# A change to a kernel

A Trainium2 kernel in Tile for eight cores. Each change is traced through the code before it is run; then its result is given, and at the end why.

## The inputs

From the reference program:

~~~python
kernel_name = 'mk_flamingo_gated_d1_seqx_r8_b95adf'
~~~

The reference program's inputs, by name, type and shape, before any split over the cores:

~~~text
x: bfloat16 [8, 128, 256]
ctx_2048: bfloat16 [8, 128, 256]
g_xattn: bfloat16 [1]
g_ffn: bfloat16 [1]
L0_xattn_ssm_kernel: bfloat16 [16, 256]
L0_xattn_D: bfloat16 [16]
L0_ffn_w_gate_up: bfloat16 [2048, 256]
L0_ffn_w_proj: bfloat16 [256, 1024]
~~~

## The kernel

This version passes the check below.

~~~python
import concourse.bass as bass
import concourse.tile as tile
from concourse import mybir
AX = ("core_a", "core_b", "hbm")
F32 = mybir.dt.float32
BF = mybir.dt.bfloat16
U16 = mybir.dt.uint16
ALU = mybir.AluOpType
ACTF = mybir.ActivationFunctionType
ENG = mybir.EngineType
GROUPS = [list(range(8))]
PIECES = [(0, 2), (2, 4), (4, 6), (6, 8)]
def input_shard_spec():
    return {
        "x": (None, AX, None),
        "ctx_2048": (None, AX, None),
        "L0_xattn_ssm_kernel": (AX, None),
        "L0_xattn_D": (AX,),
        "L0_ffn_w_gate_up": (AX, None),
        "L0_ffn_w_proj": (None, AX),
    }
def sub_ap(t, ap):
    return bass.AP(t.tensor, t.offset, [list(t.ap[0])] + [list(a) for a in ap])
def kernel(tc, ins, outs):
    nc = tc.nc
    V, A, PE, G, SP = nc.vector, nc.scalar, nc.tensor, nc.gpsimd, nc.sync
    x, ctx = ins["x"], ins["ctx_2048"]
    ker, dvec = ins["L0_xattn_ssm_kernel"], ins["L0_xattn_D"]
    wgu, wp = ins["L0_ffn_w_gate_up"], ins["L0_ffn_w_proj"]
    out = outs[0]
    with (
        tc.sbuf_pool(name="sb", bufs=1) as sb,
        tc.psum_pool(name="ps", bufs=1) as ps,
        tc.manual_schedule(engines={ENG.DVE, ENG.Activation, ENG.PE, ENG.Pool, ENG.SP}),
    ):
        C = sb.tile([128, 256], BF, name="C")
        X = sb.tile([128, 256], BF, name="X")
        WA = sb.tile([128, 8, 64], BF, name="WA")
        WB = sb.tile([128, 4, 64], BF, name="WB")
        Tl = sb.tile([128, 2, 128], BF, name="Tl")
        Td = sb.tile([128, 2, 128], BF, name="Td")
        gx = sb.tile([128, 1], BF, name="gx")
        gf = sb.tile([128, 1], BF, name="gf")
        dt_ = sb.tile([2, 1], BF, name="dt_")
        ones = sb.tile([128, 256], BF, name="ones")
        half = sb.tile([128, 1], F32, name="half")
        kpad = sb.tile([2, 384], BF, name="kpad")
        E = sb.tile([128, 256], BF, name="E")
        I = sb.tile([128, 128], BF, name="I")
        Zd = sb.tile([128, 128], BF, name="Zd")
        Zo = sb.tile([128, 128], BF, name="Zo")
        V.memset(ones[:], 1.0)
        V.memset(kpad[:, 0:128], 0.0)
        SP.dma_start(out=C[:], in_=ctx[:, :, :].rearrange("b c l -> (b c) l"))
        A.dma_start(out=X[:], in_=x[:, :, :].rearrange("b c l -> (b c) l"))
        SP.dma_start(
            out=WA[:].rearrange("p (t g) e -> p t (g e)", t=2), in_=wgu[:, :].rearrange("(t p) d -> p t d", t=2)
        )
        A.preload_act_table_set("silu_and_others")
        G.dma_start(out=kpad[:, 128:384], in_=ker[:, :])
        G.dma_start(out=dt_[:], in_=dvec[:].unsqueeze(1))
        k_ = ker[:, :]
        SP.dma_start(out=Tl[:], in_=bass.AP(k_.tensor, k_.offset + 1, [[1, 128], [256, 2], [1, 128]]))
        SP.dma_start(out=gx[:], in_=ins["g_xattn"][:].unsqueeze(0).partition_broadcast(128))
        SP.dma_start(
            out=WB[:].rearrange("p (t g) e -> p t (g e)", t=2), in_=wp[:, :].rearrange("(t p) d -> p t d", t=2)
        )
        V.memset(half[:], -0.5)
        V.memset(Zo[:], 1.0 / 256)
        G.affine_select(
            out=E[:], in_=ones[:], pattern=[[-8, 2], [-16, 8], [0, 2], [-1, 8]],
            compare_op=ALU.is_equal, fill=0.0, base=0, channel_multiplier=1,
        )
        G.affine_select(
            out=I[:], in_=ones[:, 0:128], pattern=[[-1, 128]],
            compare_op=ALU.is_equal, fill=0.0, base=0, channel_multiplier=1,
        )
        G.tensor_scalar(Zd[:], I[:], -1.0, 1.0 / 256, ALU.mult, ALU.add)
        mineA = [sb.tile([128, 2, 128], BF, name=f"mineA{t}") for t in range(2)]
        everyA = [sb.tile([128, 8, 2, 128], BF, name=f"everyA{t}") for t in range(2)]
        mineB = sb.tile([128, 256], BF, name="mineB")
        everyB = sb.tile([128, 8, 256], BF, name="everyB")
        fin = sb.tile([128, 256], BF, name="fin")
        allo = [sb.tile([128, b1 - b0, 256], BF, name=f"allo{b0}") for b0, b1 in PIECES]
        col = tc.collective(replica_groups=GROUPS, shared_outs=[everyA[0][:], everyA[1][:], everyB[:], *(a[:] for a in allo)], sems=3 + len(PIECES))
        cc = col.__enter__()
        warm = ps.tile([128, 256], F32, name="warm", tag="b3")
        def spin(n):
            for _ in range(n):
                PE.matmul(warm[:], ones[:, 0:128], ones[:], start=True, stop=True)
        kps = [ps.tile([128, 256], F32, name=f"kps{t}", tag=["k", "w"][t]) for t in range(2)]
        kx = [sb.tile([128, 256], BF, name=f"kx{t}") for t in range(2)]
        kv = [sb.tile([128, 16, 64], BF, name=f"kv{t}") for t in range(2)]
        Cr = sb.tile([128, 2, 128], BF, name="Cr")
        V.tensor_copy(Cr[:], sub_ap(C[:, 127:], [[128, 2], [-1, 128]]))
        spin(8)
        for t in range(2):
            PE.matmul(kps[t][:], Cr[:, t, :], E[:], start=True, stop=True)
        spin(8)
        for t in range(2):
            A.copy(kx[t][:], kps[t][:])
        def make_kv(t, eng, lo=0, n=16):
            eng.tensor_tensor(
                sub_ap(kv[t][:, lo:, :], [[64, n], [8, 8], [1, 8]]),
                sub_ap(kx[t][:, lo * 16:], [[16, n], [1, 8], [1, 8]]),
                sub_ap(kx[t][:, lo * 16:], [[16, n], [0, 8], [1, 8]]),
                ALU.mult,
            )
        class Quant:
            def __init__(self, W, n, tag):
                self.W, self.n = W, n
                self.asum = sb.tile([128, n], F32, name="asum" + tag)
                self.sc = sb.tile([128, n, 2], BF, name="sc" + tag)
                self.hs = sb.tile([128, n, 2], BF, name="hs" + tag)
                self.aw = sb.tile([128, n, 64], BF, name="aw" + tag)
                self.sg = sb.tile([128, n, 64], BF, name="sg" + tag)
                self.mk = sb.tile([128, n, 64], BF, name="mk" + tag)
                self.wq = sb.tile([128, n, 64], BF, name="wq" + tag)
            def v4(self, t, g):
                return t[:, g, :].rearrange("p n (a b) -> p n a b", b=2)
            def pair(self, t, g):
                return sub_ap(t[:, g, :], [[2, g.stop - g.start], [0, 32], [1, 2]])
            def reduce(self):
                V.tensor_reduce(self.asum[:], self.W[:], mybir.AxisListType.X, ALU.add, apply_absolute_value=True)
            def sign(self):
                A.activation(self.sg[:], self.W[:], ACTF.Sign)
            def scale(self, eng):
                eng.tensor_scalar(
                    self.sc[:], sub_ap(self.asum[:], [[1, self.n], [0, 2]]), 1.0 / 64, 1e-8, ALU.mult, ALU.max
                )
            def halfscale(self, eng):
                eng.tensor_scalar(self.hs[:], self.sc[:], 0.5, None, ALU.mult)
            def absolute(self):
                A.activation(self.aw[:], self.W[:], ACTF.Abs)
            def signed(self, lo, hi, eng):
                g = slice(lo, hi)
                eng.tensor_tensor(self.v4(self.sg, g), self.v4(self.sg, g), self.pair(self.sc, g), ALU.mult)
            def mask(self, lo, hi):
                g = slice(lo, hi)
                V.tensor_tensor(self.v4(self.mk, g), self.v4(self.aw, g), self.pair(self.hs, g), ALU.is_gt)
            def finish(self, lo, hi):
                g = slice(lo, hi)
                V.tensor_tensor(self.wq[:, g, :], self.mk[:, g, :], self.sg[:, g, :], ALU.mult)
                return self.wq[:, g, :].rearrange("p g e -> p (g e)")
        qa, qb = Quant(WA, 8, "A"), Quant(WB, 4, "B")
        st = sb.tile([128, 6], F32, name="st")
        mv = sb.tile([128, 2], F32, name="mv")
        ve = sb.tile([128, 1], F32, name="ve")
        rs = sb.tile([128, 1], F32, name="rs")
        Er = sb.tile([128, 256], BF, name="Er")
        Xc = sb.tile([128, 256], BF, name="Xc")
        th = sb.tile([128, 2], F32, name="th")
        V.bn_stats(st[:], X[:])
        V.bn_aggr(mv[:], st[:])
        V.tensor_tensor(kpad[:, 128:129], kpad[:, 128:129], dt_[:], ALU.add)
        for h in range(2):
            SP.dma_start(
                out=Td[:, h, :], in_=bass.AP(kpad[:].tensor, kpad[h:h + 1, 1:].offset, [[384, 1], [1, 128], [1, 128]])
            )
        SP.dma_start(out=gf[:], in_=ins["g_ffn"][:].unsqueeze(0).partition_broadcast(128))
        V.tensor_scalar(ve[:], mv[:, 1:2], 1e-5, None, ALU.add)
        G.tensor_tensor(rs[:], ve[:], half[:], ALU.pow)
        make_kv(1, G, 0, 8)
        make_kv(1, G, 8, 8)
        A.activation(Xc[:], X[:], ACTF.Identity, bias=mv[:, 0:1], scale=-1.0)
        A.activation(th[:, 0:1], gx[:], ACTF.Tanh, scale=-1.0)
        qa.reduce()
        qa.sign()
        qa.absolute()
        qa.scale(V)
        V.tensor_scalar(Er[:], E[:], rs[:], th[:, 0:1], ALU.mult, ALU.mult)
        make_kv(0, V)
        qa.halfscale(V)
        qa.signed(0, 8, V)
        qa.mask(0, 4)
        qa.mask(4, 8)
        wqA0 = qa.finish(0, 4)
        P = [sb.tile([128, 8, 8, 2, 8], BF, name=f"P{lt}") for lt in range(2)]
        y = [[ps.tile([128, 512], F32, name=f"y{lt}{h}", tag=f"b{lt * 2 + h}") for h in range(2)] for lt in range(2)]
        ys = [sb.tile([128, 512], BF, name=f"ys{lt}") for lt in range(2)]
        def kvh(t, h):
            return kv[t][:, h * 8:(h + 1) * 8, :].rearrange("p b e -> p (b e)")
        qps = ps.tile([128, 2, 256], F32, name="qps", tag="k")
        qx = sb.tile([128, 2, 256], BF, name="qx")
        xcv = [ps.tile([128, 132], F32, name=f"xc{t}", tag=f"xc{t}") for t in range(2)]
        xc = [t_[:, 0:128] for t_ in xcv]
        def ship(t, w):
            wt = ps.tile([128, 256], BF, name=f"wtA{t}", tag="wk"[t])
            for k in range(2):
                PE.transpose(wt[:, k * 128:(k + 1) * 128], w[:, k * 128:(k + 1) * 128], I[:])
            A.copy(mineA[t][:].rearrange("p k f -> p (k f)"), wt[:])
            return cc.remote_dma_broadcast_einops(
                everyA[t][:].rearrange("p r k f -> p r (k f)"), mineA[t][:].rearrange("p k f -> p (k f)"),
                remote_sem=cc.sems[t], repeat="R p f -> S p R f",
            )
        for t in range(2):
            PE.matmul(qps[:, t, :], Xc[:, t * 128:(t + 1) * 128], Er[:], start=True, stop=True)
        A.copy(qx[:, 0, :], qps[:, 0, :])
        A.copy(qx[:, 1, :], qps[:, 1, :])
        qb.sign()
        qb.absolute()
        A.activation(th[:, 1:2], gf[:], ACTF.Tanh)
        PE.matmul(y[1][0][:], Tl[:, 0, :], kvh(0, 0), start=True, stop=False)
        PE.matmul(y[1][1][:], Tl[:, 1, :], kvh(0, 1), start=True, stop=False)
        PE.matmul(y[0][0][:], Td[:, 0, :], kvh(0, 0), start=True, stop=True)
        PE.matmul(y[1][0][:], Td[:, 0, :], kvh(1, 0), start=False, stop=True)
        PE.matmul(y[0][1][:], Td[:, 1, :], kvh(0, 1), start=True, stop=True)
        incA = [ship(0, wqA0)]
        A.copy(ys[0][:], y[0][1][:])
        PE.matmul(y[1][1][:], Td[:, 1, :], kvh(1, 1), start=False, stop=True)
        A.copy(ys[1][:], y[1][1][:])
        G.tensor_scalar(th[:, 1:2], th[:, 1:2], 32.0, None, ALU.mult)
        for t in range(2):
            PE.matmul(xc[t][:], Xc[:, t * 128:(t + 1) * 128], I[:], start=True, stop=False)
        for lt, h, s0, s1 in ((0, 0, 0, 4), (0, 0, 4, 8), (1, 0, 0, 8), (0, 1, 0, 8), (1, 1, 0, 4), (1, 1, 4, 8)):
            yy = y[lt][0] if h == 0 else ys[lt]
            V.tensor_tensor(
                P[lt][:, s0:s1, :, h, :].rearrange("p s b j -> p b s j"),
                sub_ap(yy[:, s0 * 8:], [[64, 8], [8, s1 - s0], [1, 8]]),
                sub_ap(qx[:, lt, h * 128 + s0:], [[16, 8], [1, s1 - s0], [1, 8]]),
                ALU.mult,
            )
            for s in range(s0, s1):
                for t in range(2):
                    PE.matmul(
                        sub_ap(xc[t][:, h * 8:], [[16, 8], [1, 8]]),
                        (Zd if t == lt else Zo)[:], P[lt][:, s, :, h, :],
                        start=False, stop=(lt == 1 and h == 1 and s == 7),
                    )
            if lt == 1 and h == 0:
                incA.append(ship(1, qa.finish(4, 8)))
        yT = [sb.tile([128, 128], BF, name=f"yT{t}") for t in range(2)]
        sq = [sb.tile([128, 128], BF, name=f"sq{t}") for t in range(2)]
        qb.reduce()
        qb.scale(V)
        qb.signed(0, 4, V)
        A.activation(sq[0][:], xc[0][:], ACTF.Square)
        V.tensor_scalar(yT[1][:], xc[1][:], -1.0, None, ALU.mult)
        qb.halfscale(V)
        A.activation(yT[0][:], xc[0][:], ACTF.Copy, scale=-1.0)
        V.tensor_tensor(sq[1][:], yT[1][:], yT[1][:], ALU.mult)
        qb.mask(0, 4)
        xn = ps.tile([128, 256], F32, name="xn", tag="k")
        xs = sb.tile([128, 256], F32, name="xs")
        def natural(lt, lo, hi):
            ncol = slice(lt * 128, (lt + 1) * 128)
            for s in range(lo, hi):
                if s < 0:
                    PE.matmul(xn[:, ncol], I[:], X[:, ncol], start=True, stop=False)
                else:
                    PE.matmul(
                        xn[:, ncol], P[lt][:, s, :, :, :].rearrange("p b h j -> p (b h j)"), I[:],
                        start=False, stop=(s == 7),
                    )
        natural(0, -1, 7)
        for t in range(2):
            cc.wait_inc(cc.sems[t], incA[t], acquire=[everyA[t][:]])
        var = ps.tile([128, 1], F32, name="var", tag="b3")
        ve2 = sb.tile([128, 1], F32, name="ve2")
        rs2 = sb.tile([128, 1], F32, name="rs2")
        gu = [[ps.tile([128, 512], F32, name=f"gu{hf}{up}", tag=f"b{hf * 2 + up}") for up in range(2)] for hf in range(2)]
        def gate_up(hf, up, ks=(1, 0)):
            for k in ks:
                PE.matmul(
                    gu[hf][up][:], yT[k][:], everyA[hf][:, up * 4:up * 4 + 4, k, :],
                    start=(k == 1), stop=(k == 0),
                )
        gate_up(0, 0, (1,))
        for t in range(2):
            PE.matmul(var[:], sq[t][:], ones[:, 0:1], start=(t == 0), stop=(t == 1))
        V.tensor_scalar(ve2[:], var[:], 1.0 / 256, 1e-5, ALU.mult, ALU.add)
        G.tensor_tensor(rs2[:], ve2[:], half[:], ALU.pow)
        wqB = qb.finish(0, 4)
        gate_up(0, 0, (0,))
        wtB = ps.tile([128, 256], BF, name="wtB", tag="w")
        for t in range(2):
            PE.transpose(wtB[:, t * 128:t * 128 + 128], wqB[:, t * 128:t * 128 + 128], I[:])
        A.activation(mineB[:], wtB[:], ACTF.Identity, scale=th[:, 1:2])
        incB = cc.remote_dma_broadcast_einops(everyB[:], mineB[:], remote_sem=cc.sems[2], repeat="R p f -> S p R f")
        gate_up(0, 1)
        gate_up(1, 0)
        gate_up(1, 1)
        cc.wait_inc(cc.sems[2], incB, acquire=[everyB[:]])
        sil = [sb.tile([128, 256], BF, name=f"sil{i}") for i in range(4)]
        hh = [sb.tile([128, 256], BF, name=f"hh{i}") for i in range(4)]
        hs = [sb.tile([128, 256], BF, name=f"hs{i}") for i in range(4)]
        ss = sb.tile([128, 4], F32, name="ss")
        sm = sb.tile([128, 3], F32, name="sm")
        hT = [sb.tile([128, 256], BF, name=f"hT{i}") for i in range(4)]
        hTp = [ps.tile([128, 256], BF, name=f"hTp{i}", tag=["xc0", "xc1", "b0", "xc0"][i]) for i in range(4)]
        o = ps.tile([128, 256], F32, name="o", tag="w")
        rr = sb.tile([128, 1], F32, name="rr")
        def part(t, i):
            return t[i // 2][:, (i % 2) * 256:(i % 2) * 256 + 256]
        def flip(i):
            for q in range(2):
                PE.transpose(hTp[i][:, q * 128:(q + 1) * 128], hh[i][:, q * 128:(q + 1) * 128], I[:])
        def proj(i):
            for q in range(2):
                PE.matmul(
                    o[:], hT[i][:, q * 128:(q + 1) * 128], everyB[:, 2 * (2 * (i % 2) + q) + i // 2, :],
                    start=(i == 0 and q == 0), stop=(i == 3 and q == 1),
                )
        def silu(i):
            A.activation(sil[i][:], part([g[0] for g in gu], i), ACTF.Silu, scale=rs2[:])
        def glu(i):
            V.tensor_tensor(hh[i][:], part([g[1] for g in gu], i), sil[i][:], ALU.mult)
        def squares_dve(i):
            V.scalar_tensor_tensor(hs[i][:], hh[i][:], 1.0, hh[i][:], ALU.mult, ALU.mult, accum_out=ss[:, i:i + 1])
        def squares_act(i):
            A.activation(hs[i][:], hh[i][:], ACTF.Square, accum_out=ss[:, i:i + 1])
        gm = ps.tile([128, 128], F32, name="gm", tag="b1")
        def gram(i):
            for q in range(2):
                hq = hT[i][:, q * 128:(q + 1) * 128]
                PE.matmul(gm[:], hq, hq, start=(i == 0 and q == 0), stop=(i == 1 and q == 1))
        for i in range(4):
            silu(i)
        V.tensor_scalar(sm[:, 0:1], ve2[:], 1024 * 1.1920929e-07, None, ALU.mult)
        glu(0)
        flip(0)
        natural(0, 7, 8)
        natural(1, -1, 1)
        glu(1)
        flip(1)
        natural(1, 1, 5)
        A.copy(hT[0][:], hTp[0][:])
        glu(2)
        flip(2)
        A.copy(hT[1][:], hTp[1][:])
        gram(0)
        natural(1, 5, 8)
        glu(3)
        gram(1)
        flip(3)
        squares_dve(3)
        squares_act(2)
        V.tensor_copy(hT[2][:], hTp[2][:])
        proj(0)
        proj(1)
        proj(2)
        A.copy(hT[3][:], hTp[3][:])
        proj(3)
        V.tensor_scalar(sm[:, 1:2], ss[:, 3:4], sm[:, 0:1], ss[:, 2:3], ALU.add, ALU.add)
        V.tensor_tensor_reduce(
            hs[0][:, 0:128], gm[:], I[:], 1.0, sm[:, 1:2], ALU.mult, ALU.add, sm[:, 2:3]
        )
        G.tensor_tensor(rr[:], sm[:, 2:3], half[:], ALU.pow)
        A.copy(xs[:], xn[:])
        V.scalar_tensor_tensor(fin[:], o[:], rr[:], xs[:], ALU.mult, ALU.add)
        incs = []
        for i, (b0, b1) in enumerate(PIECES):
            incs.append(cc.remote_dma_broadcast_einops(
                allo[i][:], fin[16 * b0:16 * b1, :], remote_sem=cc.sems[3 + i],
                repeat="R (b q) l -> S (R q) b l", sizes={"q": 16},
            ))
        for i in range(len(PIECES)):
            cc.wait_inc(cc.sems[3 + i], incs[i], acquire=[allo[i][:]])
        col.__exit__(None, None, None)
        for i, (b0, b1) in enumerate(PIECES):
            (SP if i % 2 == 0 else A).dma_start(out=out[b0:b1, :, :].rearrange("b p l -> p b l"), in_=allo[i][:])
~~~

## The check

Each version is built for the chip and then run in the instruction-level simulator with its race detector on. The run must end, and the outputs must be finite and agree with the reference within bounds. A version can fail by a data race, a semaphore race, a deadlock, NaN or inf, wrong values, a read of memory that it has not written, or a refusal by the build. The simulator fills memory that was never written with NaN and refuses most reads of bytes that still belong to an earlier tile. Tile gives a tile its slot at its first write; tiles of one tag take their slots in the order in which the code first writes them, while other ready work may be reordered; a deadlock over slots is found when the kernel is built.

## Change 1, to the kernel above

~~~diff
--- before.py
+++ after.py
@@ -135,9 +135,9 @@
             def signed(self, lo, hi, eng):
                 g = slice(lo, hi)
                 eng.tensor_tensor(self.v4(self.sg, g), self.v4(self.sg, g), self.pair(self.sc, g), ALU.mult)
-            def mask(self, lo, hi):
+            def mask(self, lo, hi, eng):
                 g = slice(lo, hi)
-                V.tensor_tensor(self.v4(self.mk, g), self.v4(self.aw, g), self.pair(self.hs, g), ALU.is_gt)
+                eng.tensor_tensor(self.v4(self.mk, g), self.v4(self.aw, g), self.pair(self.hs, g), ALU.is_gt)
             def finish(self, lo, hi):
                 g = slice(lo, hi)
                 V.tensor_tensor(self.wq[:, g, :], self.mk[:, g, :], self.sg[:, g, :], ALU.mult)
@@ -171,9 +171,10 @@
         V.tensor_scalar(Er[:], E[:], rs[:], th[:, 0:1], ALU.mult, ALU.mult)
         make_kv(0, V)
         qa.halfscale(V)
-        qa.signed(0, 8, V)
-        qa.mask(0, 4)
-        qa.mask(4, 8)
+        qa.signed(0, 4, V)
+        qa.mask(0, 4, V)
+        qa.signed(4, 8, G)
+        qb.reduce()
         wqA0 = qa.finish(0, 4)
         P = [sb.tile([128, 8, 8, 2, 8], BF, name=f"P{lt}") for lt in range(2)]
         y = [[ps.tile([128, 512], F32, name=f"y{lt}{h}", tag=f"b{lt * 2 + h}") for h in range(2)] for lt in range(2)]
@@ -210,6 +211,7 @@
         PE.matmul(y[1][1][:], Td[:, 1, :], kvh(1, 1), start=False, stop=True)
         A.copy(ys[1][:], y[1][1][:])
         G.tensor_scalar(th[:, 1:2], th[:, 1:2], 32.0, None, ALU.mult)
+        qa.mask(4, 8, G)
         for t in range(2):
             PE.matmul(xc[t][:], Xc[:, t * 128:(t + 1) * 128], I[:], start=True, stop=False)
         for lt, h, s0, s1 in ((0, 0, 0, 4), (0, 0, 4, 8), (1, 0, 0, 8), (0, 1, 0, 8), (1, 1, 0, 4), (1, 1, 4, 8)):
@@ -227,19 +229,26 @@
                         (Zd if t == lt else Zo)[:], P[lt][:, s, :, h, :],
                         start=False, stop=(lt == 1 and h == 1 and s == 7),
                     )
+            if lt == 0 and h == 0 and s1 == 8:
+                qb.scale(V)
+                qb.signed(0, 4, G)
             if lt == 1 and h == 0:
+                qb.halfscale(V)
+            if lt == 0 and h == 1:
                 incA.append(ship(1, qa.finish(4, 8)))
         yT = [sb.tile([128, 128], BF, name=f"yT{t}") for t in range(2)]
         sq = [sb.tile([128, 128], BF, name=f"sq{t}") for t in range(2)]
-        qb.reduce()
-        qb.scale(V)
-        qb.signed(0, 4, V)
+        qb.mask(0, 4, V)
+        wqB = qb.finish(0, 4)
+        wtB = ps.tile([128, 256], BF, name="wtB", tag="w")
+        for t in range(2):
+            PE.transpose(wtB[:, t * 128:t * 128 + 128], wqB[:, t * 128:t * 128 + 128], I[:])
         A.activation(sq[0][:], xc[0][:], ACTF.Square)
         V.tensor_scalar(yT[1][:], xc[1][:], -1.0, None, ALU.mult)
-        qb.halfscale(V)
         A.activation(yT[0][:], xc[0][:], ACTF.Copy, scale=-1.0)
         V.tensor_tensor(sq[1][:], yT[1][:], yT[1][:], ALU.mult)
-        qb.mask(0, 4)
+        A.activation(mineB[:], wtB[:], ACTF.Identity, scale=th[:, 1:2])
+        incB = cc.remote_dma_broadcast_einops(everyB[:], mineB[:], remote_sem=cc.sems[2], repeat="R p f -> S p R f")
         xn = ps.tile([128, 256], F32, name="xn", tag="k")
         xs = sb.tile([128, 256], F32, name="xs")
         def natural(lt, lo, hi):
@@ -270,13 +279,7 @@
             PE.matmul(var[:], sq[t][:], ones[:, 0:1], start=(t == 0), stop=(t == 1))
         V.tensor_scalar(ve2[:], var[:], 1.0 / 256, 1e-5, ALU.mult, ALU.add)
         G.tensor_tensor(rs2[:], ve2[:], half[:], ALU.pow)
-        wqB = qb.finish(0, 4)
         gate_up(0, 0, (0,))
-        wtB = ps.tile([128, 256], BF, name="wtB", tag="w")
-        for t in range(2):
-            PE.transpose(wtB[:, t * 128:t * 128 + 128], wqB[:, t * 128:t * 128 + 128], I[:])
-        A.activation(mineB[:], wtB[:], ACTF.Identity, scale=th[:, 1:2])
-        incB = cc.remote_dma_broadcast_einops(everyB[:], mineB[:], remote_sem=cc.sems[2], repeat="R p f -> S p R f")
         gate_up(0, 1)
         gate_up(1, 0)
         gate_up(1, 1)
@@ -285,7 +288,7 @@
         hh = [sb.tile([128, 256], BF, name=f"hh{i}") for i in range(4)]
         hs = [sb.tile([128, 256], BF, name=f"hs{i}") for i in range(4)]
         ss = sb.tile([128, 4], F32, name="ss")
-        sm = sb.tile([128, 3], F32, name="sm")
+        sm = sb.tile([128, 4], F32, name="sm")
         hT = [sb.tile([128, 256], BF, name=f"hT{i}") for i in range(4)]
         hTp = [ps.tile([128, 256], BF, name=f"hTp{i}", tag=["xc0", "xc1", "b0", "xc0"][i]) for i in range(4)]
         o = ps.tile([128, 256], F32, name="o", tag="w")
@@ -323,29 +326,27 @@
         natural(1, -1, 1)
         glu(1)
         flip(1)
-        natural(1, 1, 5)
+        natural(1, 1, 4)
         A.copy(hT[0][:], hTp[0][:])
         glu(2)
         flip(2)
         A.copy(hT[1][:], hTp[1][:])
         gram(0)
-        natural(1, 5, 8)
         glu(3)
+        flip(3)
         gram(1)
-        flip(3)
-        squares_dve(3)
+        V.tensor_tensor_reduce(hs[3][:], hh[3][:], hh[3][:], 1.0, sm[:, 0:1], ALU.mult, ALU.add, sm[:, 1:2])
         squares_act(2)
         V.tensor_copy(hT[2][:], hTp[2][:])
         proj(0)
         proj(1)
+        natural(1, 4, 8)
         proj(2)
         A.copy(hT[3][:], hTp[3][:])
         proj(3)
-        V.tensor_scalar(sm[:, 1:2], ss[:, 3:4], sm[:, 0:1], ss[:, 2:3], ALU.add, ALU.add)
-        V.tensor_tensor_reduce(
-            hs[0][:, 0:128], gm[:], I[:], 1.0, sm[:, 1:2], ALU.mult, ALU.add, sm[:, 2:3]
-        )
-        G.tensor_tensor(rr[:], sm[:, 2:3], half[:], ALU.pow)
+        V.tensor_tensor_reduce(hs[0][:, 0:128], gm[:], I[:], 1.0, sm[:, 1:2], ALU.mult, ALU.add, sm[:, 2:3])
+        V.tensor_tensor(sm[:, 3:4], sm[:, 2:3], ss[:, 2:3], ALU.add)
+        G.tensor_tensor(rr[:], sm[:, 3:4], half[:], ALU.pow)
         A.copy(xs[:], xn[:])
         V.scalar_tensor_tensor(fin[:], o[:], rr[:], xs[:], ALU.mult, ALU.add)
         incs = []
~~~

### Trace

1. The diff in order.
   - `mask` gains an `eng` argument (SBUF `mk`, `aw`, `hs`).
   - `qa.signed` splits into 0:4 on V and 4:8 on G. `qa.mask(4, 8)` moves to G, and `qb.reduce()` moves up.
   - `qa.mask(4, 8, G)` now stands after the `th` multiply by 32.
   - In the P loop, `qb.scale(V)` and `qb.signed(0, 4, G)` follow trip (0,0,4,8), `qb.halfscale(V)` follows (1,0), and `ship(1, ...)` follows (0,1).
   - After the loop, `finish`, `wtB` (tag w), `mineB` and `incB` (sems[2]) move ahead of `xn` (tag k).
   - `sm` grows from 3 to 4 columns. `natural(1, ...)` is cut at 4, `flip(3)` precedes `gram(1)`, and the sum of squares is regrouped.

2. Call sites of `mask`. All three now pass an engine: `qa.mask(0, 4, V)`, `qa.mask(4, 8, G)` and `qb.mask(0, 4, V)`. No call without `eng` remains in the printed code.

3. Are the G operands legal? `signed` and `mask` touch only `sg`, `sc`, `mk`, `aw` and `hs`, all from `sb.tile`, so no PSUM reaches GpSimd, which the Trainium skill's PSUM page forbids. Each pattern is the partition plus [n],[32],[2], with a stride of 0 in `pair`; `make_kv(1, G, ...)` already runs such a three-level broadcast there. `is_gt` as a `tensor_tensor` op on G is new. The skill does not list compare operations per engine. The printed code has G doing `mult` and `pow` this way and `affine_select` with `is_equal`. This remains a small open risk, with no line showing a refusal.

4. Can V and G clash in `qa.sg`? `finish(0, 4)` on V reads groups 0..3, bytes 0 to 511 of each partition. `signed(4, 8, G)` writes groups 4..7, bytes 512 to 1023, so they are disjoint. `sc` is written by `qa.scale(V)` before either reader, and `sg` by `qa.sign()` on A. `mk` splits the same way. `finish(4, 8)` reads `mk` and `sg` 4:8, both written by G earlier in the code, and these are ordinary tile dependencies from G to V.

5. Could that wait form a cycle?
   - V's loop order is P(0,0,0:4), P(0,0,4:8), `qb.scale`, P(1,0), `qb.halfscale`, P(0,1), `qa.finish(4,8)`, P(1,1,0:4), P(1,1,4:8).
   - G's order is `make_kv(1)`, `qa.signed(4,8)`, the `th` multiply, `qa.mask(4,8)`, `qb.signed`. The engine that issues the broadcasts is not printed; even on G, `ship(0)` waits for `mineA[0]`.
   - `mineA[0]` needs A's copy, after the PE transposes, after the y matmuls. Those need `kv[1]` from G's earlier work and Td/Tl loads. A computes `th[:, 1:2]` before that copy.
   - `qb.signed` needs `qb.scale(V)`, which needs `qb.reduce()`, and V reaches both before it waits on G. The chain runs forward only.

6. First writes for B. `WB` is filled by the fifth SP load, before the kpad-dependent Td loads, so the earlier `qb.reduce()` waits only for that load. `asum` → `scale` → `sc` → G `signed` and V `halfscale`. `sg` and `aw` come from `qb.sign()` and `qb.absolute()` on A before the loop. `qb.mask` reads `hs`, written after trip (1,0). `finish` reads `mk` and G's `sg`. All written under these names before being read.

7. Tag k: `kps0`, `qps`, `wtA1`, `xn`. `qps` is read by the two `qx` copies on A, before the loop. `ship(1)` now takes k after trip (0,1), still ahead of `natural(0, -1, 7)`, and `wtA1` is emptied by A's copy into `mineA[1]`. On A that copy follows `ys[1]` and precedes `sq[0]`. Tag w: `kps1`, `wtA0`, `wtB`, `o`. `wtA0` is released by the `mineA[0]` copy; `wtB` by the `mineB` activation, well before `proj(0)`. Order stays consistent.

8. Does the earlier `wtB` stall PE against V? After the loop, PE runs two `wtB` transposes waiting for `wqB`. V reaches `qb.mask` and `finish` without needing the last xc matmul; only the later `yT[1]` needs it, and that is already issued ahead of `wtB` on PE. A then does `sq[0]`, `yT[0]`, `mineB`. The transposes go to bank w, so the xc banks keep their accumulation bits.

9. `incB` now starts before the waits on sems[0] and sems[1]. It uses sems[2] and its own `everyB`, waited for by `cc.wait_inc(cc.sems[2], incB, ...)` before proj. No semaphore is shared, `mineB` is written once, and its scale `th[:, 1:2]` was multiplied on G much earlier.

10. `natural(1)`: trips are -1,0; then 1,2,3; then 4..7. That is X plus all eight s, with stop at 7. The start of `natural(1)` clears bits in bank k, but `natural(0, 7, 8)` has already finished its columns. The proj matmuls between lie in bank w. `A.copy(xs[:], xn[:])` comes after the last.

11. `flip(3)` before `gram(1)`: `hTp3` takes xc0 after `hTp0`, freed by the `hT[0]` copy on A. `hh[3]` comes from `glu(3)`, now directly ahead on V. `gm` takes b1 after `gu01`, whose readers `glu(0)` and `glu(1)` precede `gram(0)`. `gram(1)` waits for `hT[1]`, copied by A before `squares_act(2)`. No wait points backwards.

12. Is the sum complete? sm0 = 1024·eps·ve2. First reduce: sm1 = sm0 + Σh3². Second: sm2 = sm1 + trace(gm), which holds Σh0² + Σh1². Then sm3 = sm2 + ss2, with ss2 from `squares_act(2)`. The old form fed the initial value through the same argument and reached the same total. Column 3 exists in the widened `sm`, `ss` column 3 is no longer read, and `rr` uses sm3. Accumulators are F32, and all start at partition 0.

13. Forecast: a pass. The riskiest new access is G's share of `sg`/`mk` 4:8 read by V; `incA.append(ship(1, qa.finish(4, 8)))`, after both G writes in the code and on disjoint bytes from V's half, closes it. The remaining doubt is `is_gt` on G and unseen issue engines.

Verdict before the run: it passes the check (chance of passing: 88 in 100).

### Result

The version was refused by the build.

~~~text
AssertionError: tensor_tensor on nc.gpsimd: is_gt with in0 dt.bfloat16, in1 dt.bfloat16 and out dt.bfloat16 has no Pool-engine datapath: with a floating-point out the Pool engine runs only pow, or add, subtract and mult on floating-point inputs (neuron-cc: NCC_IBIR766 "the Pool engine only supports pow/add/subtract/mult for float TensorTensor", or NCC_IXCG966 / NCC_IXCG083 when in0 is a 32- or 64-bit integer); use nc.vector.tensor_tensor
~~~

## Trying a fix

The message refuses a `tensor_tensor` on GpSimd with `is_gt` and bfloat16 in0, in1 and out: for a floating-point out that engine offers only pow, add, subtract and mult. Step 3 left this as an open risk. In `mask`, the operands `aw`, `hs` and `mk` are all BF and the operation is `ALU.is_gt`. The change gave `mask` an `eng` argument, and `qa.mask(4, 8, G)` sends that comparison to G. The other two calls, `qa.mask(0, 4, V)` and `qb.mask(0, 4, V)`, stay on V, and both `signed` calls on G use `mult`, which is allowed. A repair can supply the same comparison on an engine that has it, before `qa.finish(4, 8)`. Passing V at that one call does so and keeps its later place and the rest of the regrouping.

~~~diff
--- before.py
+++ after.py
@@ -212,5 +212,5 @@
         A.copy(ys[1][:], y[1][1][:])
         G.tensor_scalar(th[:, 1:2], th[:, 1:2], 32.0, None, ALU.mult)
-        qa.mask(4, 8, G)
+        qa.mask(4, 8, V)
         for t in range(2):
             PE.matmul(xc[t][:], Xc[:, t * 128:(t + 1) * 128], I[:], start=True, stop=False)
~~~

All comparisons now run on V, where the kernel before the change ran them, and G keeps only `mult` for `signed`. The mask reads `aw` and `hs`, both produced before the P loop, and writes `mk` groups 4 to 7 before `finish` reads them, so no new wait points backwards. No tile or slot is added. The remaining risk is a second fault hidden by the build's refusal, in the moved `wtB` or the regrouped sums. Chance of passing: 88 in 100.

The patched version passed the check.

The pass confirms that the comparison was the fault the build met and that no second fault hid behind it in the check; the patched version was not run on a chip. The patch cures the fault for the check and gives up one mask on G beside V. The call could also stand on V just ahead of `qa.finish(4, 8)`. "All comparisons now run on V" is false: both `affine_select` calls on G compare with `is_equal`. All `mask` comparisons do.

## Why change 1 failed

The deciding rule comes from the build: whether GpSimd can run a `tensor_tensor` depends on its ALU operation together with its dtypes, and a `tensor_tensor` comparison with a floating-point output is outside what that engine runs. Before change 1 the hard-coded `V.tensor_tensor` in `mask` kept every `is_gt` on VectorE, whatever the caller did.

On a chip. The build refuses this version, so no program exists and nothing reaches a chip.

The trace in hindsight. Step 3 went wrong. It picked out the right instruction, "`is_gt` as a `tensor_tensor` op on G is new", then ended on "This remains a small open risk, with no line showing a refusal". That closes on the absence of a rule. It also leaned on `affine_select` with `is_equal`, which is a different instruction and says nothing about which ALU operations `tensor_tensor` has on G. Its sentence "The skill does not list compare operations per engine" was too broad as well: the engine table on the Trainium skill's architecture page names compare among VectorE's elementwise work and not in GpSimd's row.

The printed code gave a warning, though not the rule: every `tensor_tensor` that the passing kernel gives to G uses `mult` or `pow`, and the only `is_gt` ran on V. A reader who knew the Pool engine's short list of float operations could settle it from that one line and the `BF` declarations.

Step 13 repeated the doubt but ranked the disjoint `sg`/`mk` access as riskiest and forecast a pass. Steps 4 and 5, on ordering between V and G, concern a version that the build refused; the pass of the patched version bears out the order for what it kept, `signed` on G read by V. Two side remarks were also loose, without bearing on the refusal. Step 5 says V reaches `qb.reduce()` and `qb.scale(V)` before it waits on G, but V's write of `Er` stands ahead of both and already reads `rs` from G; that wait is for earlier work and closes no cycle. Step 12 writes "trace(gm)", where the product with `I` leaves each partition only its own diagonal entry of `gm`.

To carry over. When a `tensor_tensor` moves from VectorE to GpSimd, check its ALU operation as well as its memory and dtypes: by this message a float output there allows only pow, or add, subtract and mult on floating-point inputs, so a bf16 `is_gt` is refused. Another instruction's compare on the same engine is no evidence.
